# A change to a kernel

A Trainium2 kernel in raw Bass. Each change is traced through the code before it is run; then its result is given, and at the end why.

## The reference

~~~python
import numpy as np
import jax
import jax.numpy as jnp
def _softmax(x, axis=-1):
    return jax.nn.softmax(x, axis=axis)
def _gelu(x):
    return jax.nn.gelu(x, approximate=True)
def _silu(x):
    return jax.nn.silu(x)
def _sigmoid(x):
    return jax.nn.sigmoid(x)
def _layernorm(x, axis=-1, eps=1e-05):
    m = jnp.mean(x, axis=axis, keepdims=True)
    v = jnp.var(x, axis=axis, keepdims=True)
    return (x - m) / jnp.sqrt(v + eps)
def _scatter_add(tgt, idx, src, axis=0):
    return tgt.at[idx].add(src)
def _segment_sum(src, seg, n):
    return jax.ops.segment_sum(src, seg, n)
kernel_name = 'mk_adaln_ffn_d1_seqx_r2_d1fd78'
def setup_inputs(seed: int=0):
    np.random.seed(seed)
    _w = jnp.asarray
    def _rec_inputs():
        import jax
        import jax.numpy as jnp
        _rk = jax.random.key(seed)
        x = 7.22e-05 + 1 * jax.random.normal(jax.random.fold_in(_rk, 1), (8, 512, 1024), jnp.float32)
        _lenS = 512 - jax.random.randint(jax.random.fold_in(_rk, 7), (8,), 0, max(1, 512 // 4) + 1, jnp.int32)
        _lenS2 = 512 - jax.random.randint(jax.random.fold_in(_rk, 8), (8,), 0, max(1, 512 // 4) + 1, jnp.int32)
        cond_2048 = jax.random.bernoulli(jax.random.fold_in(_rk, 11), 0.8975, (8, 1024)).astype(jnp.float32)
        return (x, cond_2048)
    x, cond_2048 = _rec_inputs()
    def _L0_cond_setup():
        import jax, jax.numpy as jnp
        import numpy as np
        import math
        D_MODEL = 512
        NUM_HEAD = 16
        NEG_INF = -1e+30
        key = jax.random.key(seed)
        k_x, k_m, k_q, k_k, k_v = jax.random.split(key, 5)
        B, C, T = (4, D_MODEL, 1024)
        x = jax.random.normal(k_x, (B, C, T), dtype=jnp.float32)
        mask = (jax.random.uniform(k_m, (B, T)) < 0.9).astype(jnp.float32)
        limit = math.sqrt(6.0 / (C + C))
        Wq = jax.random.uniform(k_q, (C, C), minval=-limit, maxval=limit, dtype=jnp.float32)
        Wk = jax.random.uniform(k_k, (C, C), minval=-limit, maxval=limit, dtype=jnp.float32)
        Wv = jax.random.uniform(k_v, (C, C), minval=-limit, maxval=limit, dtype=jnp.float32)
        b = jnp.zeros((1,), dtype=jnp.float32)
        return {'x': x, 'mask': mask, 'Wq': Wq, 'Wk': Wk, 'Wv': Wv, 'b': b}
    _L0_cond_all = _L0_cond_setup()
    _L0_cond_in = {k: v for k, v in _L0_cond_all.items() if k in ('Wq', 'Wk', 'Wv', 'b')}
    del _L0_cond_all
    def _L0_ffn_setup():
        import jax, jax.numpy as jnp
        import numpy as np
        EPS = 1e-07
        def per_token_quant_int8(x, eps=EPS):
            absmax = jnp.max(jnp.abs(x), axis=-1, keepdims=True)
            scale = jnp.maximum(absmax, eps) / 127.0
            q = jnp.clip(jnp.round(x / scale), -128, 127).astype(jnp.int8)
            return (q, scale)
        key = jax.random.key(seed)
        k1, k2, k3, k4 = jax.random.split(key, 4)
        B, S, IN, OUT = (4, 2048, 1024, 1024)
        x = jax.random.normal(k1, (B, S, IN), dtype=jnp.float32)
        weight = jax.random.randint(k2, (OUT, IN), -127, 128, dtype=jnp.int32).astype(jnp.int8)
        w_scale = jax.random.uniform(k3, (OUT, 1), dtype=jnp.float32) * 0.01 + 0.0001
        bias = jax.random.normal(k4, (OUT,), dtype=jnp.float32)
        return {'x': x, 'weight': weight, 'w_scale': w_scale, 'bias': bias}
    _L0_ffn_all = _L0_ffn_setup()
    _L0_ffn_in = {k: v for k, v in _L0_ffn_all.items() if k in ('weight', 'w_scale', 'bias')}
    del _L0_ffn_all
    return {'x': x, 'cond_2048': cond_2048, 'L0_cond_Wq': _L0_cond_in['Wq'], 'L0_cond_Wk': _L0_cond_in['Wk'], 'L0_cond_Wv': _L0_cond_in['Wv'], 'L0_cond_b': _L0_cond_in['b'], 'L0_ffn_weight': _L0_ffn_in['weight'], 'L0_ffn_w_scale': _L0_ffn_in['w_scale'], 'L0_ffn_bias': _L0_ffn_in['bias']}
def reference(x, cond_2048, L0_cond_Wq, L0_cond_Wk, L0_cond_Wv, L0_cond_b, L0_ffn_weight, L0_ffn_w_scale, L0_ffn_bias):
    import jax
    import jax.numpy as jnp
    def _L0_cond_ref(x, mask, Wq, Wk, Wv, b):
        import jax, jax.numpy as jnp
        import numpy as np
        import math
        D_MODEL = 512
        NUM_HEAD = 16
        NEG_INF = -1e+30
        B, C, T = x.shape
        H = NUM_HEAD
        Dh = C // H
        def proj(W):
            y = jnp.einsum('oc,bct->bto', W, x)
            return y.reshape(B, T, H, Dh).transpose(0, 2, 1, 3)
        Q, K, V = (proj(Wq), proj(Wk), proj(Wv))
        att = jnp.einsum('bhqd,bhkd->bhqk', Q, K) * (1.0 / math.sqrt(Dh))
        att = att + b[0]
        m = mask[:, None, None, :]
        att = att * m + (1.0 - m) * NEG_INF
        att = jax.nn.softmax(att, axis=-1)
        y = jnp.einsum('bhqk,bhkd->bhqd', att, V)
        y = y.transpose(0, 2, 1, 3).reshape(B, T, C)
        return y.transpose(0, 2, 1)
    def _L0_ffn_ref(x, weight, w_scale, bias):
        import jax, jax.numpy as jnp
        import numpy as np
        EPS = 1e-07
        def per_token_quant_int8(x, eps=EPS):
            absmax = jnp.max(jnp.abs(x), axis=-1, keepdims=True)
            scale = jnp.maximum(absmax, eps) / 127.0
            q = jnp.clip(jnp.round(x / scale), -128, 127).astype(jnp.int8)
            return (q, scale)
        q, in_scale = per_token_quant_int8(x)
        acc = jnp.einsum('bsk,nk->bsn', q, weight, preferred_element_type=jnp.int32)
        out = acc.astype(jnp.float32) * in_scale * w_scale[:, 0] + bias
        return out.astype(jnp.float16)
    x = x + _L0_ffn_ref(_L0_cond_ref(x, cond_2048, L0_cond_Wq, L0_cond_Wk, L0_cond_Wv, L0_cond_b), L0_ffn_weight, L0_ffn_w_scale, L0_ffn_bias)
    return x
_drawn_inputs = setup_inputs
def setup_inputs(seed=0):
    import zlib
    import numpy as np
    out = dict(_drawn_inputs(seed))
    spreads = {}
    factors = {}
    for name, (base, spread) in spreads.items():
        noise = np.random.default_rng([zlib.crc32(name.encode()), seed]).standard_normal(out[name].shape)
        drawn = base * np.exp(spread * noise) if base else spread * noise
        out[name] = jnp.asarray(drawn.astype(out[name].dtype))
    for name, factor in factors.items():
        out[name] = (out[name] * factor).astype(out[name].dtype)
    return out
~~~

## The kernel

This version passes the check below. Parts that the changes do not touch are left out, as marked.

~~~python
from contextlib import ExitStack
import concourse.bass as bass
from concourse import mybir
ALU = mybir.AluOpType
ACT = mybir.ActivationFunctionType
AX_X = mybir.AxisListType.X
F32 = mybir.dt.float32
F32R = mybir.dt.float32r
BF16 = mybir.dt.bfloat16
F16 = mybir.dt.float16
I8 = mybir.dt.int8
I32 = mybir.dt.int32
P = 128
B, C, T = 8, 512, 1024
H, DH = 16, 32
GH = P // DH
G = H // GH
STEPS = B * G
CT = C // P
TT = T // P
N = 512
QH = T // N
NEG = -1e30
LIFT = 2.0 ** 33
EPS = 1e-07
MAGIC = 1.5 * 2.0 ** 23
ROW_BIAS = 3 * DH
ROW_MAX = ROW_BIAS + 2
ROWS = ROW_MAX + 2
UNITS = QH * TT * GH
PAIRS = GH * TT
CHUNK = PAIRS // 2
LOADS_K, LOADS_Q = 16 * 5, 16 * 3
RING = 8
PAIRS_OF_TILES = ((0, 1), (2, 3), (4, 5), (6, 7))
PAIRED = ((0, 2, 3), (0, 1, 2))
FIRST = 1
ADDED = ((2, 3, 5, 7), (6, 3, 5, 7))
ADDS = len(ADDED[0])
FREED = [{FIRST: 1, **{tile: k + 1 for k, tile in enumerate(added)}} for added in ADDED]
LAST = STEPS - 1
OWN = 20
EARLY = (UNITS - OWN) // 2
HALVES = 2 * PAIRS
BURST = 2 * GH
RINGS = 4
WARM_FIRST, WARM_LAST = 8, 20
TURN_1, SUMS_1, TURN_0, TURN_Q, FFN, SUMS_0 = 20, 27, 52, 55, 58, 59
SKEW = SUMS_1
EXTRAS = {TURN_1: ("turn",), SUMS_1: ("sums",), TURN_0: ("turn",), TURN_Q: ("turn_q",),
          FFN: ("ffn0", "ffn1"), SUMS_0: ("unused", "sums")}
USES = [(kind, t) for t in range(UNITS) for kind in ("max",) + EXTRAS.get(t, ())]
PLACE = {use: i for i, use in enumerate(USES)}
assert len(USES) % RINGS == 0
ROUND, INTS = 43, 51
SCORES = 3
MAX_ROWS = 16
GROUPS = 3 * TT
STAGES = 2 * CT
PROJECTED = GROUPS * B
def wait(eng, sem, value):
    if not isinstance(value, int) or value > 0:
        eng.wait_ge(sem, value)
def score_bank(s, t):
    if isinstance(s, int) and s == LAST and t > SKEW:
        return (t - SKEW - 1 + SCORES) % (SCORES + 1)
    return (t - (t > SKEW)) % SCORES
def score_before(s, t):
    earlier = [(i - UNITS, score_bank(None, i)) for i in range(UNITS)] + [(i, score_bank(s, i)) for i in range(t)]
    used = [i for i, bank in earlier if bank == score_bank(s, t)]
    return used[-1] if used else None
def max_of_slot(s, t):
    return (s + 1, (t - OWN) // 2) if t >= OWN else (s, (t + UNITS - OWN) // 2)
def has_max(t, ahead):
    return ahead or t < OWN
def load_q(eng, qk_d, q_stack, s, par, half, k, loaded):
    part = (0, 0, 1)[k]
    rows = qk_d[part][bass.ds(s * P, P), half * N:(half + 1) * N].rearrange("(h r) t -> r h t", h=GH)
    eng.dma_start(q_stack[par][k * DH:(k + 1) * DH, half, :, :].bitcast(F32), rows).then_inc(loaded[par], 16)
def load_k(eng, qk_d, k_stack, s, par, k, loaded):
    part = (2, 3, 2)[k]
    rows = qk_d[part][bass.ds(s * P, P), :].rearrange("(h r) t -> r h t", h=GH)
    eng.dma_start(k_stack[par][k * DH:(k + 1) * DH, :, :].bitcast(F32), rows).then_inc(loaded[par], 16)
def load_bias(eng, bias_d, k_stack, s, par, part, loaded):
    row = bias_d[part][bass.ds(s, 1), :].rearrange("o (h t) -> o h t", h=1).to_broadcast([1, GH, T])
    eng.dma_start(k_stack[par][ROW_BIAS + part:ROW_BIAS + part + 1, :, :].bitcast(F32), row).then_inc(loaded[par], 16)
def set_rows(nc, q_stack, k_stack, stack_set):
    nc.gpsimd.memset(k_stack[ROW_BIAS:ROWS, :, :].bitcast(F32), 1.0).then_inc(stack_set, 1)
    nc.gpsimd.memset(q_stack[ROW_BIAS:ROWS, :, :, :].bitcast(F32), LIFT).then_inc(stack_set, 1)
def row_max(pe, bank, q_stack, k_stack, par, pair, half, rowmax_done):
    chunk, h, qt = pair // CHUNK, pair // GH % GH, pair % GH
    pe.matmul(bank[:, :], q_stack[par][0:ROW_MAX, chunk, h, qt * P:(qt + 1) * P],
              k_stack[par][0:ROW_MAX, h, half * N:(half + 1) * N], start=True, stop=True).then_inc(rowmax_done, 1)
def reduce_max(nc, dve, bank, half_max, s, pair, half, rowmax_done, neg_max_done):
    dve.wait_ge(rowmax_done, HALVES * s + 2 * pair + half + 1)
    nc.vector.tensor_reduce(half_max[:, pair // CHUNK, pair % CHUNK, half:half + 1], bank[:, :],
                            AX_X, ALU.max, negate=True).then_inc(neg_max_done, 1)
def join_max(nc, dve, half_max, neg_max, s, chunk, neg_max_done, joined):
    dve.wait_ge(neg_max_done, HALVES * s + 2 * CHUNK * (chunk + 1))
    nc.vector.tensor_reduce(neg_max[:, chunk, :].rearrange("p (d c) -> p d c", d=2),
                            half_max[:, chunk, :, :].rearrange("p (o c) k -> p o c k", o=1).to_broadcast([P, 2, CHUNK, 2]),
                            AX_X, ALU.min).then_inc(joined, 1)
def turn_max(pe, buf, neg_max, ident, s, chunk, joined, maxT_done):
    pe.wait_ge(joined, 2 * s + chunk + 1)
    pe.transpose(buf[0:2 * CHUNK, 0:P], neg_max[:, chunk, :], ident[:, :]).then_inc(maxT_done, 1)
def high_max(nc, act, buf, max_parts, marks, s, chunk, maxT_done, max_rows, max_hi_done):
    act.wait_ge(maxT_done, 2 * s + chunk + 1)
    wait(act, max_rows[chunk], MAX_ROWS * s)
    nc.scalar.activation(max_parts[:, chunk, :], buf[0:2 * CHUNK, 0:P], ACT.Identity, scale=marks[:, 1:2]).then_inc(max_hi_done, 1)
def low_max(nc, dve, buf, max_parts, marks, s, chunk, max_hi_done, max_lo_done):
    dve.wait_ge(max_hi_done, 2 * s + chunk + 1)
    nc.vector.scalar_tensor_tensor(max_parts[:, chunk, :], buf[0:2 * CHUNK, 0:P], marks[:, 0:1],
                                   max_parts[:, chunk, :].bitcast(F32), ALU.mult, ALU.subtract).then_inc(max_lo_done, 1)
def store_max(sp, q_stack, max_parts, par, chunk, max_rows):
    dst = q_stack[par][ROW_MAX:ROW_MAX + 2, chunk, :, :]
    sp.dma_start(dst.bitcast(F32), max_parts[:, chunk, :].bitcast(F32)).then_inc(max_rows[chunk], 16)
def project(nc, x, mask, wqT, wkT, wvT, qk_d, v_d, bias_d, cond_b, fw, wT, ws_rep, fb_rep, w_scale, f_bias,
# ... lines 118 to 121 left out
    QHI, QLO, KHI, KLO = range(4)
    with ExitStack() as ctx:
        sb = lambda name, shape, dt: ctx.enter_context(nc.sbuf_tensor(name, shape, dt))
        sem = lambda name: sems.enter_context(nc.semaphore(name))
# ... lines 126 to 167 left out
        V_BANKS = tuple((bank + SCORES - TT) % SCORES for bank in range(SCORES))
        TURN_BANK = banks[7]
        TURN_AFTER = CHUNK + 2
        TURN_STORE = TURN_AFTER * 4 // (3 * CT)
# ... lines 172 to 175 left out
            def load_w(w):
                sp.wait_ge(w_lo_done, CT + w - 1)
                sp.dma_start(w_raw[:, :, :], weights[w].rearrange("(a p) o -> p a o", p=P)).then_inc(w_loaded, 16)
            def load_x(b, par):
                sp.wait_ge(x_lo_done, CT * b)
                sp.wait_ge(x_hi_done, CT * b)
                sp.dma_start(x_raw[:, :, :], x[bass.ds(b * C, C), :].rearrange("(a p) t -> p a t", p=P)).then_inc(x_loaded, 16)
                wait(sp, k_scaled_done, TT * (b - 1))
                sp.dma_start(mask_rep[:, par, :], mask[bass.ds(b, 1), :].to_broadcast([P, T])).then_inc(mask_loaded[par], 16)
# ... lines 185 to 242 left out
        def _(pe):
            def product(par, kind, i, k, bank):
                a, term = divmod(k, 3)
                wp, xp = ((w_hi, x_hi), (w_hi, x_lo), (w_lo, x_hi))[term]
                if kind < 2:
                    g, th = divmod(i, 2)
                    lhsT = wp[:, kind, a, g * P:(g + 1) * P]
                    rhs = xp[par][:, a, th * N:(th + 1) * N]
                else:
                    lhsT = xp[par][:, a, i * P:(i + 1) * P]
                    rhs = wp[:, kind, a, :]
                return pe.matmul(bank[:, :], lhsT, rhs, start=(k == 0), stop=(k == 3 * CT - 1))
            def batch(b, par, last=False):
                first = isinstance(b, int) and b == 0
                if first:
                    for a in range(CT):
# ... lines 259 to 264 left out
                        for i in range(TT):
                            for k in (3 * a + 1, 3 * a + 2):
                                mm = product(par, 0, i, k, banks[i])
                            if a == CT - 1:
                                mm.then_inc(proj_done, 1)
                for n in range(TT if first else 0, GROUPS - TT if last else GROUPS):
                    kind, i = divmod(n, TT)
                    if first and i == 0:
# ... lines 273 to 279 left out
                    elif kind == 1:
                        pe.wait_ge(q_lo_done, TT * b + i + 1)
                    else:
                        pe.wait_ge(k_scaled_done, TT * b + i + 1)
                    for k in range(3 * CT):
                        mm = product(par, kind, i, k, banks[i])
                    mm.then_inc(proj_done, 1)
                if last:
# ... lines 288 to 290 left out
                    for i in range(TT):
                        if i < len(V_BANKS):
                            pe.wait_ge(k_scaled_done, TT * b + V_BANKS[i] + 1)
                        else:
                            pe.wait_ge(v_done, TT * b + i - len(V_BANKS) + 1)
                        for k in range(3 * CT):
# ... lines 297 to 323 left out
        def _(act):
            def split_x(b, par):
                act.wait_ge(x_loaded, 16 * b)
                for a in range(CT):
                    if a == 0:
                        wait(act, proj_done, GROUPS * (b - 1))
                    nc.scalar.activation(x_hi[par][:, a, :], x_raw[:, a, :], ACT.Copy).then_inc(x_hi_done, 1)
# ... lines 331 to 337 left out
            def split_w(w):
                act.wait_ge(w_loaded, 16 * w)
                nc.scalar.activation(w_hi[:, w, :, :], w_raw[:, :, :], ACT.Copy).then_inc(w_hi_done, 1)
            split_w(1)
            def batch(b, par, last=False):
                for n in range(GROUPS):
# ... lines 344 to 353 left out
                    elif kind == 1:
                        act.wait_ge(k_scaled_done, TT * b + i + 1)
                        nc.scalar.activation(part_hi[:, slot, half], k_scaled[:, i % 2, :], ACT.Copy).then_inc(k_hi_done, 1)
                    else:
                        act.wait_ge(proj_done, GROUPS * b + n + 1)
                        wait(act, v_stored[i % 2], 16 * (b * TT // 2 + i // 2))
                        bank = banks[V_BANKS[i % len(V_BANKS)] if last else i]
                        nc.scalar.activation(v_out[:, i % 2, :], bank[:, :], ACT.Copy).then_inc(v_done, 1)
                        if last and i == TURN_STORE - 1:
# ... lines 363 to 378 left out
        def _(dve):
# ... lines 380 to 386 left out
            def split_w(w):
                dve.wait_ge(w_hi_done, CT + w)
                nc.vector.tensor_tensor(w_lo[:, w, :, :], w_raw[:, :, :], w_hi[:, w, :, :].bitcast(F32),
                                        ALU.subtract).then_inc(w_lo_done, 1)
            split_w(1)
            def batch(b, par):
# ... lines 393 to 400 left out
                for i in range(TT):
                    th = i % 2
                    if i == 0:
                        dve.wait_ge(mask_loaded[par], 16 * (b // 2 + 1) if isinstance(b, int) else 8 * (b - par) + 16)
                    dve.wait_ge(proj_done, GROUPS * b + TT + i + 1)
                    wait(dve, k_lo_done, TT * b + i - 1)
# ... lines 407 to 442 left out
        def _(pool):
# ... lines 444 to 447 left out
            def split_x(b, par):
                for a in range(CT):
                    pool.wait_ge(x_hi_done, CT * b + a + 1)
                    nc.gpsimd.tensor_tensor(x_lo[par][:, a, :], x_raw[:, a, :], x_hi[par][:, a, :].bitcast(F32),
                                            ALU.subtract).then_inc(x_lo_done, 1)
            def batch(b, par, last=False):
                if last:
# ... lines 455 to 457 left out
                    pool.wait_ge(stack_set, 2)
                else:
                    split_x(b + 1, 1 - par)
                for i in range(TT):
# ... lines 462 to 473 left out
def attend(nc, x, qk_d, v_d, bias_d, fw, ws_rep, fb_rep, out,
# ... lines 475 to 478 left out
    with ExitStack() as ctx:
        sb = lambda name, shape, dt: ctx.enter_context(nc.sbuf_tensor(name, shape, dt))
        sem = lambda name: sems.enter_context(nc.semaphore(name))
# ... lines 482 to 484 left out
        sums_turned = sb("sums_turned", [P, N // DH, DH], F32)
        recips = sb("recips", [P, N // DH], F32)
        factor = sb("factor", [P, 2, N], F32)
        y = sb("y", [P, T], F32)
        q_int = sb("q_int", [P, T], BF16)
        qT = sb("qT", [P, TT, P], BF16)
        absmax = sb("absmax", [P, 2], F32)
        floor = sb("floor", [P, 1], F32)
        scale = sb("scale", [P, 1], F32)
        inv_scale = sb("inv_scale", [P, 1], F32)
        prod = sb("prod", [P, 2, N], F32)
        half16 = sb("half16", [P, 2, N], F16)
        ident16 = sb("ident16", [P, P], BF16)
        ones = sb("ones", [P, DH], F32)
        magic = sb("magic", [P, 2], F32)
        score = banks[0:SCORES]
        score = score + [ring[PLACE["unused", SUMS_0] % RINGS]]
        pv = banks[7]
        res = v_out[:, :, :].rearrange("p a c -> p (a c)")
        const_set = sem("const_set")
        ident16_set = sem("ident16_set")
        zeroed = sem("zeroed")
        res_loaded = sem("res_loaded")
        out_stored = sem("out_stored")
        score_done = sem("score_done")
        pv_done = sem("pv_done")
        sum_done = sem("sum_done")
        qT_done = sem("qT_done")
        ffn_done = sem("ffn_done")
        exp_done = sem("exp_done")
        y_raw_done = sem("y_raw_done")
        sums_out = sem("sums_out")
        qT_out = sem("qT_out")
        recip_done = sem("recip_done")
        factor_done = sem("factor_done")
        y_done = sem("y_done")
        absmax_done = sem("absmax_done")
        floor_done = sem("floor_done")
        scale_done = sem("scale_done")
        inv_done = sem("inv_done")
        rounded = sem("rounded")
        q_done = sem("q_done")
        prod_done = sem("prod_done")
        acc_done = sem("acc_done")
        pair_begun = sem("pair_begun")
        pair_done = [sem(f"pair_done{i}") for i in range(len(PAIRS_OF_TILES))]
        half_done = sem("half_done")
        last_rounded = sem("last_rounded")
        last_q_done = sem("last_q_done")
        last_half_done = sem("last_half_done")
        last_res_done = sem("last_res_done")
        res_done = sem("res_done")
        def halves_before(s, half):
            return QH * s + half
        def pairs_before(s, half, i):
            return s * sum(i in paired for paired in PAIRED) + half * (i in PAIRED[0])
        def ring_of(use):
            return ring[PLACE[use] % RINGS]
        def all_steps(eng, body):
            body(0, 0, prev=False)
            body(1, 1)
            body(2, 0)
            with eng.Fori(1, STEPS // 2 - 2) as pair:
                body(2 * pair + 1, 1)
                body(2 * pair + 2, 0)
            body(STEPS - 3, 1)
            body(STEPS - 2, 0)
            body(STEPS - 1, 1, ahead=False)
        def uses(s, par):
            return (s - par) // 2 + 1
        @block.sync
        def _(sp):
            def store_out(s, half):
                sp.wait_ge(res_done, 2 * s + half + 1)
                sp.dma_start(out[bass.ds(s * P, P), half * N:(half + 1) * N],
                             res[:, half * N:(half + 1) * N]).then_inc(out_stored, 16)
            def step(s, par, prev=True, ahead=True):
                first = isinstance(s, int) and s == 0
                second = not isinstance(s, int) or s >= 2
                if ahead and not first:
                    sp.wait_ge(score_done, UNITS * s)
                    for part in range(2):
                        load_bias(sp, bias_d, k_stack, s + 1, 1 - par, part, k_loaded)
                    for k in range(3):
                        load_k(sp, qk_d, k_stack, s + 1, 1 - par, k, k_loaded)
                if second:
                    store_out(s - 2, 0)
                sp.wait_ge(max_lo_done, 2 * s + 2)
                store_max(sp, q_stack, max_parts, par, 1, max_rows)
                if ahead:
                    for k in range(3):
                        load_q(sp, qk_d, q_stack, s + 1, 1 - par, 1, k, q2_loaded)
                    if first:
                        for i in range(2):
                            sp.wait_ge(v_stored[i], 16 * B * TT // 2)
                    wait(sp, pv_done, QH * TT * s)
                    sp.dma_start(v_in[:, 1 - par, :, :], v_d[bass.ds(s + 1, 1)].rearrange("o p a c -> (o p) a c")).then_inc(v_loaded[1 - par], 16)
                if not isinstance(s, int) or s + 2 < STEPS:
                    sp.wait_ge(score_done, UNITS * s + UNITS // 2)
                    for k in range(3):
                        load_q(sp, qk_d, q_stack, s + 2, par, 0, k, q1_loaded)
                if ahead:
                    sp.wait_ge(max_lo_done, 2 * s + 3)
                    store_max(sp, q_stack, max_parts, 1 - par, 0, max_rows)
            sp.wait_ge(proj_done, PROJECTED)
            for k in range(3):
                load_q(sp, qk_d, q_stack, 1, 1, 0, k, q1_loaded)
            for k in range(3):
                load_k(sp, qk_d, k_stack, 1, 1, k, k_loaded)
            sp.wait_ge(stack_set, 3)
            for part in range(2):
                load_bias(sp, bias_d, k_stack, 1, 1, part, k_loaded)
            all_steps(sp, step)
# ... lines 598 to 606 left out
        def _(pe):
            def taken(s, use):
                kind, t = use
                if kind == "unused":
                    return False
                if not isinstance(s, int):
                    return True
                if kind == "max":
                    return 0 <= max_of_slot(s, t)[0] < STEPS
                if use == ("turn", TURN_0):
                    return 0 <= s < LAST
                if use in (("turn", TURN_1), ("sums", SUMS_0)):
                    return 0 <= s < STEPS
                return 0 <= s - 1 < STEPS
            def wait_ring(s, use):
                kind, t = use
# ... lines 623 to 625 left out
                elif kind == "sums":
                    pe.wait_ge(sums_out, 2 * s + (t == SUMS_0))
                elif kind == "turn":
                    pe.wait_ge(max_lo_done, 2 * s + (2 if t == TURN_1 else 3))
                elif kind == "turn_q":
                    pe.wait_ge(qT_out, s)
                else:
                    pe.wait_ge(prod_done, 2 * s - (kind == "ffn0"))
            def take_ring(s, use):
                if isinstance(s, int) and s == 0 and PLACE[use] < RINGS:
                    pe.wait_ge(neg_max_done, 2 * EARLY)
                else:
                    back, i = s, PLACE[use] - RINGS
                    while True:
                        if i < 0:
                            back, i = back - 1, i + len(USES)
                        if taken(back, USES[i]):
                            break
                        i -= RINGS
                    wait_ring(back, USES[i])
                return ring_of(use)
            def scores(s, par, t):
                half, kt, h = t // (TT * GH), t // GH % TT, t % GH
                if isinstance(s, int) and s == 0 and t < SCORES:
                    pe.wait_ge(v_done, B * TT - SCORES + 1 + t)
                if t % (UNITS // 2) == 0:
                    pe.wait_ge(max_rows[half], MAX_ROWS * (s + 1))
                if score_before(s, t) is None:
                    pe.wait_ge(neg_max_done, HALVES * STEPS)
                else:
                    wait(pe, exp_done, UNITS * s + score_before(s, t) + 1)
                pe.matmul(score[score_bank(s, t)][:, :], k_stack[par][0:ROWS, h, kt * P:(kt + 1) * P],
                          q_stack[par][0:ROWS, half, h, :], start=True, stop=True).then_inc(score_done, 1)
            def next_max(s, par, t):
                own, pair = max_of_slot(s, t)
                stack = 1 - par if t >= OWN else par
                if t % 2 == 0:
                    if isinstance(own, int) and (own, pair) == (1, 0):
                        pe.wait_ge(stack_set, 4)
                    if pair == 0:
                        pe.wait_ge(k_loaded[stack], LOADS_K * uses(own, stack))
                        pe.wait_ge(q1_loaded[stack], LOADS_Q * uses(own, stack))
                    if pair == CHUNK:
                        pe.wait_ge(q2_loaded[stack], LOADS_Q * uses(own, stack))
                row_max(pe, take_ring(s, ("max", t)), q_stack, k_stack, stack, pair, t % 2, rowmax_done)
            def weigh(s, par, kt):
                half = kt // TT
                pe.wait_ge(exp_done, UNITS * s + GH * (kt + 1))
                if kt == 0:
                    pe.wait_ge(v_loaded[par], 16 * uses(s, par))
                if kt % TT == 0:
                    wait(pe, y_raw_done, 2 * s + half)
                for h in range(GH):
                    mm = pe.matmul(pv[h * DH:(h + 1) * DH, :], v_in[:, par, kt % TT, h * DH:(h + 1) * DH],
                                   probs[:, kt % RING, h, :], start=(kt % TT == 0), stop=(kt % TT == TT - 1))
                mm.then_inc(pv_done, 1)
            def sum_rows(s, half, buf):
                if isinstance(s, int) and (s, half) == (0, 0):
                    pe.wait_ge(const_set, 3)
                pe.wait_ge(acc_done, ADDS * halves_before(s, half) + ADDS)
                for h in range(GH):
                    mm = pe.matmul(buf[h * DH:(h + 1) * DH, 0:N], ones[:, :], acc[:, half, h, :], start=True, stop=True)
                mm.then_inc(sum_done, 1)
            def sum_tile(tile, buf, start=False, stop=False):
                if tile == PAIRS_OF_TILES[0][1]:
                    pe.wait_ge(pair_done[0], 16 * QH * STEPS)
                else:
                    pe.wait_ge(exp_done, UNITS * LAST + GH * (TT + tile + 1))
                for h in range(GH):
                    mm = pe.matmul(buf[h * DH:(h + 1) * DH, 0:N], ones[:, :], probs[:, tile, h, :], start=start, stop=stop)
                if stop:
                    mm.then_inc(sum_done, 1)
            def turn_q(s):
                if isinstance(s, int) and s == 0:
                    pe.wait_ge(ident16_set, 1)
                    pe.wait_ge(fw_done, 1)
                pe.wait_ge(q_done, s + 1)
                if isinstance(s, int) and s == LAST:
                    pe.wait_ge(last_q_done, 1)
                buf16 = take_ring(s + 1, ("turn_q", TURN_Q))[:, :].bitcast(BF16)
                for tt in range(TT):
                    tr = pe.transpose(buf16[:, tt * P:(tt + 1) * P], q_int[:, tt * P:(tt + 1) * P], ident16[:, :])
                tr.then_inc(qT_done, 1)
            def ffn(s):
                pe.wait_ge(qT_out, s + 1)
                for half in range(2):
                    buf = take_ring(s + 1, (f"ffn{half}", FFN))
                    cols = slice(half * N, (half + 1) * N)
                    for tt in range(TT):
                        mm = pe.matmul(buf[:, :], qT[:, tt, :], fw[:, tt, cols], start=(tt == 0), stop=(tt == TT - 1))
                    mm.then_inc(ffn_done, 1)
            def step(s, par, prev=True, ahead=True):
                for t in range(UNITS):
                    scores(s, par, t)
                    if has_max(t, ahead):
                        next_max(s, par, t)
                    if t == GH - 1 and prev:
                        for kt in (QH * TT - 2, QH * TT - 1):
                            weigh(s - 1, 1 - par, kt)
                    if t == FFN and prev:
                        ffn(s - 1)
                    if t % BURST == GH - 1 and t > GH:
                        for kt in (t // GH - 2, t // GH - 1):
                            weigh(s, par, kt)
                    if t == TURN_1:
                        turn_max(pe, take_ring(s, ("turn", t)), neg_max, ident, s, 1, joined, maxT_done)
                    if t == SUMS_1 and prev:
                        sum_rows(s - 1, 1, take_ring(s, ("sums", t)))
                    if t == TURN_0 and ahead:
                        turn_max(pe, take_ring(s, ("turn", t)), neg_max, ident, s + 1, 0, joined, maxT_done)
                    if t == TURN_Q and prev:
                        turn_q(s - 1)
                    if t == SUMS_0 and ahead:
                        sum_rows(s, 0, take_ring(s, ("sums", t)))
                    if not ahead and t == UNITS - 13:
                        last_sums = take_ring(STEPS, ("sums", SUMS_1))
                        sum_tile(2, last_sums, start=True)
                    if not ahead and t == UNITS - 5:
                        for tile in (3, 4, 5):
                            sum_tile(tile, last_sums)
                    if not ahead and t == UNITS - 1:
                        sum_rows(s, 0, take_ring(s, ("sums", SUMS_0)))
                        for kt in (QH * TT - 2, QH * TT - 1):
                            weigh(s, par, kt)
                        for tile in (6, 7, 1):
                            sum_tile(tile, last_sums, stop=tile == 1)
                        for i in range(WARM_LAST):
                            pe.matmul(score[0][:, :], k_stack[par][0:ROWS, 0, 0:P], q_stack[par][0:ROWS, 1, 0, :], start=True, stop=True)
            for s in range(STEPS):
                step(s, s % 2, prev=s > 0, ahead=s < LAST)
            turn_q(LAST)
            ffn(LAST)
        @block.scalar
        def _(act):
            def exps(s, t):
                half, kt, h = t // (TT * GH), t // GH % TT, t % GH
                if h == 0:
                    wait(act, pv_done, QH * TT * s + t // GH - RING + 1)
                    before = halves_before(s, half) - 1
                    if kt in FREED[1 - half]:
                        wait(act, acc_done, ADDS * before + FREED[1 - half][kt])
                    else:
                        wait(act, pair_done[kt // 2], 16 * pairs_before(s, half, kt // 2))
                act.wait_ge(score_done, UNITS * s + t + 1)
                nc.scalar.activation(probs[:, kt, h, :], score[score_bank(s, t)][:, :], ACT.Exp).then_inc(exp_done, 1)
            def take_y(s, half):
                act.wait_ge(pv_done, QH * TT * s + (half + 1) * TT)
                wait(act, y_done, 2 * (s - 1) + half + 1)
                nc.scalar.activation(y_raw[:, half, :], pv[:, :], ACT.Copy).then_inc(y_raw_done, 1)
            def round_rows(s, cols=slice(0, T)):
                if s == 0:
                    act.wait_ge(const_set, 3)
                act.wait_ge(inv_done, s + 1)
                nc.scalar.activation(y[:, cols], y[:, cols], ACT.Identity, bias=magic[:, 0:1], scale=inv_scale[:, 0:1]).then_inc(rounded, 1)
            def make_ints(s, cols=slice(0, T)):
                act.wait_ge(rounded, s + 1)
                wait(act, qT_done, s)
                nc.scalar.activation(q_int[:, cols], y[:, cols], ACT.Identity, bias=magic[:, 1:2]).then_inc(q_done, 1)
            def store_out(s, half):
                act.wait_ge(res_done, 2 * s + half + 1)
                act.dma_start(out[s * P:(s + 1) * P, half * N:(half + 1) * N],
                              res[:, half * N:(half + 1) * N]).then_inc(out_stored, 16)
            def load_res(s):
                wait(act, out_stored, 32 * s)
                act.dma_start(res[:, :], x[s * P:(s + 1) * P, :]).then_inc(res_loaded, 16)
            def step(s, prev=True, ahead=True):
                for t in range(UNITS):
                    exps(s, t)
                    if t == GH - 1 and prev:
                        take_y(s - 1, 1)
                    if t == TURN_1:
                        high_max(nc, act, ring_of(("turn", t)), max_parts, marks, s, 1, maxT_done, max_rows, max_hi_done)
                    if t == UNITS // 2 + GH - 1:
                        take_y(s, 0)
                    if t == ROUND and prev:
                        round_rows(s - 1)
                    if t == INTS and prev:
                        make_ints(s - 1)
                        if s >= 2:
                            store_out(s - 2, 1)
                    if t == SUMS_0 and prev:
                        load_res(s - 1)
                    if t == TURN_0 and ahead:
                        high_max(nc, act, ring_of(("turn", t)), max_parts, marks, s + 1, 0, maxT_done, max_rows, max_hi_done)
            for i in range(2):
                act.wait_ge(part_stored[i], 16 * B * STAGES)
# ... lines 812 to 814 left out
            make_ints(LAST, slice(0, N))
        @block.vector
        def _(dve):
            dve.wait_ge(proj_done, PROJECTED)
            for i in range(2):
                dve.wait_ge(part_stored[i], 16 * B * STAGES)
            nc.vector.memset(ones[:, :], 1.0).then_inc(const_set, 1)
            nc.vector.memset(magic[:, 0:1], MAGIC).then_inc(const_set, 1)
            nc.vector.memset(magic[:, 1:2], -MAGIC).then_inc(const_set, 1)
            def recip(s, half, buf):
                dve.wait_ge(sum_done, 2 * s + half + 1)
                wait(dve, recip_done, 2 * s + half)
                nc.vector.transpose(sums_turned[:, :, :].rearrange("p b c -> p (b c)"), buf[:, 0:N]).then_inc(sums_out, 1)
                dve.wait_ge(sums_out, 2 * s + half + 1)
                wait(dve, factor_done, 2 * s + half)
                nc.vector.reciprocal(recips[:, :], sums_turned[:, :, 0]).then_inc(recip_done, 1)
            def spread(s, half):
                dve.wait_ge(recip_done, 2 * s + half + 1)
                wait(dve, y_done, 2 * (s - 1) + half + 1)
                nc.vector.transpose(factor[:, half, :].rearrange("p (b c) -> p b c", c=DH),
                                    recips[:, :].rearrange("p (b o) -> p b o", o=1).to_broadcast([P, N // DH, DH])).then_inc(factor_done, 1)
            def take_absmax(s, half):
                dve.wait_ge(y_done, 2 * s + half + 1)
                nc.vector.tensor_reduce(absmax[:, half:half + 1], y[:, half * N:(half + 1) * N], AX_X, ALU.max,
                                        apply_absolute_value=True).then_inc(absmax_done, 1)
            def take_floor(s):
                dve.wait_ge(absmax_done, 2 * s + 1)
                nc.vector.tensor_scalar(floor[:, :], absmax[:, 0:1], EPS, None, ALU.max).then_inc(floor_done, 1)
            def scales(s):
                dve.wait_ge(absmax_done, 2 * s + 2)
                dve.wait_ge(floor_done, s + 1)
                wait(dve, prod_done, 2 * s)
                nc.vector.tensor_scalar(scale[:, :], absmax[:, 1:2], floor[:, 0:1], 1.0 / 127.0, ALU.max, ALU.mult).then_inc(scale_done, 1)
                dve.wait_ge(scale_done, s + 1)
                nc.vector.reciprocal(inv_scale[:, :], scale[:, :]).then_inc(inv_done, 1)
            def normalise_last():
                dve.wait_ge(factor_done, 2 * STEPS)
                dve.wait_ge(pv_done, QH * TT * STEPS)
                dve.wait_ge(q_done, LAST)
                nc.vector.tensor_tensor(y[:, N:2 * N], pv[:, :], factor[:, 1, :], ALU.mult).then_inc(y_done, 1)
            def round_last():
                dve.wait_ge(inv_done, STEPS)
                nc.vector.tensor_scalar(y[:, N:2 * N], y[:, N:2 * N], inv_scale[:, 0:1], MAGIC, ALU.mult, ALU.add).then_inc(last_rounded, 1)
                dve.wait_ge(last_rounded, 1)
                dve.wait_ge(qT_done, LAST)
                nc.vector.tensor_scalar(q_int[:, N:2 * N], y[:, N:2 * N], -MAGIC, None, ALU.add).then_inc(last_q_done, 1)
            def finish_last():
                dve.wait_ge(prod_done, 2 * STEPS)
                dve.wait_ge(res_done, 2 * LAST)
                nc.vector.tensor_tensor(half16[:, 1, :], prod[:, 1, :], fb_rep[:, N:2 * N], ALU.add).then_inc(last_half_done, 1)
                dve.wait_ge(last_half_done, 1)
                dve.wait_ge(res_loaded, 16 * STEPS)
                nc.vector.tensor_tensor(res[:, N:2 * N], res[:, N:2 * N], half16[:, 1, :], ALU.add).then_inc(last_res_done, 1)
            def take_qT(s):
                dve.wait_ge(qT_done, s + 1)
                wait(dve, ffn_done, 2 * s)
                nc.vector.tensor_copy(qT[:, :, :].rearrange("p a b -> p (a b)"), ring_of(("turn_q", TURN_Q))[:, :].bitcast(BF16)[:, 0:T]).then_inc(qT_out, 1)
            def scale_product(s, half):
                dve.wait_ge(ffn_done, 2 * s + half + 1)
                wait(dve, half_done, 2 * (s - 1) + half + 1)
                nc.vector.scalar_tensor_tensor(prod[:, half, :], ring_of((f"ffn{half}", FFN))[:, :], scale[:, 0:1],
                                               ws_rep[:, half * N:(half + 1) * N], ALU.mult, ALU.mult).then_inc(prod_done, 1)
            def step(s, par, prev=True, ahead=True):
                for t in range(UNITS):
                    if has_max(t, ahead):
                        own, pair = max_of_slot(s, t)
                        reduce_max(nc, dve, ring_of(("max", t)), half_max, own, pair, t % 2, rowmax_done, neg_max_done)
                    if t == OWN - 1:
                        join_max(nc, dve, half_max, neg_max, s, 1, neg_max_done, joined)
                    if t == GH - 1 and prev:
                        spread(s - 1, 0)
                    if t == TURN_1 - 1 and prev:
                        take_absmax(s - 1, 0)
                        take_floor(s - 1)
                    if t == TURN_1:
                        low_max(nc, dve, ring_of(("turn", t)), max_parts, marks, s, 1, max_hi_done, max_lo_done)
                    if t == SUMS_1 and prev:
                        recip(s - 1, 1, ring_of(("sums", t)))
                    if t == SUMS_1 + 4 and prev:
                        spread(s - 1, 1)
                    if t == ROUND - 4 and prev:
                        take_absmax(s - 1, 1)
                        scales(s - 1)
                    if t == OWN + 2 * CHUNK - 1 and ahead:
                        join_max(nc, dve, half_max, neg_max, s + 1, 0, neg_max_done, joined)
                    if t == TURN_0 and ahead:
                        low_max(nc, dve, ring_of(("turn", t)), max_parts, marks, s + 1, 0, max_hi_done, max_lo_done)
                    if t == TURN_Q and prev:
                        take_qT(s - 1)
                    if t == FFN and prev:
                        for half in range(2):
                            scale_product(s - 1, half)
                    if t == SUMS_0 and ahead:
                        recip(s, 0, ring_of(("sums", t)))
            for s in range(STEPS):
                step(s, s % 2, prev=s > 0, ahead=s < LAST)
            recip(LAST, 0, ring_of(("sums", SUMS_0)))
            spread(LAST, 0)
            take_absmax(LAST, 0)
            take_floor(LAST)
            recip(LAST, 1, ring_of(("sums", SUMS_1)))
            spread(LAST, 1)
            normalise_last()
            take_absmax(LAST, 1)
            scales(LAST)
            round_last()
            take_qT(LAST)
            for half in range(2):
                scale_product(LAST, half)
            finish_last()
        @block.gpsimd
        def _(pool):
            pool.wait_ge(proj_done, PROJECTED)
# ... lines 928 to 935 left out
            def begin_pair(s, half, i):
                a, b = PAIRS_OF_TILES[i]
                pool.wait_ge(pv_done, QH * TT * s + half * TT + b + 1)
                if a > b:
                    pool.wait_ge(exp_done, UNITS * s + GH * (half * TT + a + 1))
                pool.sem_inc(pair_begun, 1)
                pool.dma_start(probs[:, b, :, :], probs[:, a, :, :], accum_op=ALU.add).then_inc(pair_done[i], 16)
            def add(s, half, k):
                tile = ADDED[half][k]
                if tile % 2 == 1 and tile // 2 in PAIRED[half]:
                    pool.wait_ge(pair_done[tile // 2], 16 * (pairs_before(s, half, tile // 2) + 1))
                else:
                    pool.wait_ge(exp_done, UNITS * s + GH * (half * TT + tile + 1))
                if k == 0:
                    pool.wait_ge(pair_done[0], 16 * (halves_before(s, half) + 1))
                    wait(pool, sum_done, halves_before(s, half) - 1)
                    first = probs[:, FIRST, :, :]
                else:
                    pool.wait_ge(acc_done, ADDS * halves_before(s, half) + k)
                    first = acc[:, half, :, :]
                nc.gpsimd.tensor_tensor(acc[:, half, :, :], first, probs[:, tile, :, :], ALU.add).then_inc(acc_done, 1)
            def normalise(s, half):
                pool.wait_ge(factor_done, 2 * s + half + 1)
                pool.wait_ge(y_raw_done, 2 * s + half + 1)
                if half == 0:
                    wait(pool, q_done, s)
                nc.gpsimd.tensor_tensor(y[:, half * N:(half + 1) * N], y_raw[:, half, :], factor[:, half, :],
                                        ALU.mult).then_inc(y_done, 1)
            def add_bias(s, half):
                pool.wait_ge(prod_done, 2 * s + half + 1)
                nc.gpsimd.tensor_tensor(half16[:, half, :], prod[:, half, :], fb_rep[:, half * N:(half + 1) * N],
                                        ALU.add).then_inc(half_done, 1)
            def add_residual(s, half):
                cols = slice(half * N, (half + 1) * N)
                pool.wait_ge(half_done, 2 * s + half + 1)
                pool.wait_ge(res_loaded, 16 * (s + 1))
                nc.gpsimd.tensor_tensor(res[:, cols], res[:, cols], half16[:, half, :], ALU.add).then_inc(res_done, 1)
# ... lines 973 to 1010 left out
def program(nc, x, mask, wqT, wkT, wvT, cond_b, wT, w_scale, f_bias, out):
    x = x.rearrange("b c t -> (b c) t")
    out = out.rearrange("b c t -> (b c) t")
    qk_d = [nc.dram_tensor(f"qk_part{i}", [B * C, T], F32, kind="Internal").ap() for i in range(4)]
    v_d = nc.dram_tensor("v_steps", [STEPS, P, TT, P], F32, kind="Internal").ap()
    bias_d = [nc.dram_tensor(f"bias_part{i}", [STEPS, T], F32, kind="Internal").ap() for i in range(2)]
    with ExitStack() as ctx:
        fw = ctx.enter_context(nc.sbuf_tensor("fw", [P, TT, T], BF16))
        ws_rep = ctx.enter_context(nc.sbuf_tensor("ws_rep", [P, T], F32))
        fb_rep = ctx.enter_context(nc.sbuf_tensor("fb_rep", [P, T], F32))
        q_stack = [ctx.enter_context(nc.sbuf_tensor(f"q_stack{i}", [P, QH, GH, N], F32R)) for i in range(2)]
        k_stack = [ctx.enter_context(nc.sbuf_tensor(f"k_stack{i}", [P, GH, T], F32R)) for i in range(2)]
        half_max = ctx.enter_context(nc.sbuf_tensor("half_max", [P, 2, CHUNK, 2], F32))
        neg_max = ctx.enter_context(nc.sbuf_tensor("neg_max", [P, 2, 2 * CHUNK], F32))
        max_parts = ctx.enter_context(nc.sbuf_tensor("max_parts", [2 * CHUNK, 2, P], F32R))
        marks = ctx.enter_context(nc.sbuf_tensor("marks", [2 * CHUNK, 2], F32))
        ident = ctx.enter_context(nc.sbuf_tensor("ident", [P, P], F32))
        v_out = ctx.enter_context(nc.sbuf_tensor("v_out", [P, 2, C], F32))
        v_in = ctx.enter_context(nc.sbuf_tensor("v_in", [P, 2, TT, P], F32))
        score = [ctx.enter_context(nc.psum_tensor(f"score{i}", [P, N], F32)) for i in range(SCORES)]
        ring = [ctx.enter_context(nc.psum_tensor(f"ring{i}", [P, N], F32)) for i in range(RINGS)]
        pv = ctx.enter_context(nc.psum_tensor("pv", [P, N], F32))
        banks = score + ring + [pv]
        stack_set, rowmax_done, neg_max_done, ident_set, joined, maxT_done, max_hi_done, max_lo_done, proj_done, v_done, fw_done = (
            ctx.enter_context(nc.semaphore(name)) for name in
            ("stack_set", "rowmax_done", "neg_max_done", "ident_set", "joined", "maxT_done", "max_hi_done", "max_lo_done",
             "proj_done", "v_done", "fw_done"))
        k_loaded, q1_loaded, q2_loaded, max_rows, v_stored, v_loaded, part_stored = (
            [ctx.enter_context(nc.semaphore(f"{name}{i}")) for i in range(2)]
# ... lines 1040 to 1048 left out
def kernel(x, cond_2048, L0_cond_Wq, L0_cond_Wk, L0_cond_Wv, L0_cond_b, L0_ffn_weight, L0_ffn_w_scale, L0_ffn_bias):
# ... lines 1050 to 1060 left out
    for name, a in laid_out.items():
        a = np.ascontiguousarray(a)
        arrays[name] = a
        aps.append(nc.dram_tensor(name, a.shape, mybir.dt.from_np(a.dtype), kind="ExternalInput").ap())
    aps.append(nc.dram_tensor("out", (B, C, T), F32, kind="ExternalOutput").ap())
    program(nc, *aps)
    r = run_bass_kernel_spmd(nc, [arrays], core_ids=[0])
    return r.results[0]["out"]
~~~

## The check

Each version is built for the chip and then run in the instruction-level simulator with its race detector on. The run must end, and the outputs must be finite and agree with the reference within bounds. A version can fail by a data race, a semaphore race, a deadlock, NaN or inf, wrong values, a read of memory that it has not written, or a refusal by the build. The simulator fills memory that was never written with NaN and refuses most reads of bytes that still belong to an earlier tile.

## Change 1, to the kernel above

~~~diff
--- before.py
+++ after.py
@@ -45,7 +45,7 @@
 BURST = 2 * GH
 RINGS = 4
 WARM_FIRST, WARM_LAST = 8, 20
-TURN_1, SUMS_1, TURN_0, TURN_Q, FFN, SUMS_0 = 20, 27, 52, 55, 58, 59
+TURN_1, SUMS_1, TURN_0, TURN_Q, FFN, SUMS_0 = 20, 27, 52, 54, 58, 59
 SKEW = SUMS_1
 EXTRAS = {TURN_1: ("turn",), SUMS_1: ("sums",), TURN_0: ("turn",), TURN_Q: ("turn_q",),
           FFN: ("ffn0", "ffn1"), SUMS_0: ("unused", "sums")}
~~~

### Trace

1. The diff has one hunk. `TURN_Q` goes from 55 to 54. Through `EXTRAS`, `USES` and `PLACE` it moves the ("turn_q", t) entry, the PSUM ring bank of turn_q and of max 55, and the slots at which PE runs `turn_q(s - 1)` and DVE runs `take_qT(s - 1)`. No shape or semaphore changes.

2. Recounting `USES`: max t sits at place t up to 20, turn 21, max 21 at 22, max 27 at 28, sums 29, max 28 at 30, max 52 at 54, turn 55, max 53 at 56, max 54 at 57. Before, max 55 was 58 and turn_q was 59. Now turn_q is 58 and max 55 is 59. Then max 56 to 58 are 60 to 62, ffn0 63, ffn1 64, max 59 65, unused 66, sums 67, max 63 71. The length stays 72, so `assert len(USES) % RINGS == 0` holds. Banks change only here: turn_q goes from ring[3] to ring[2], and max 55 from ring[2] to ring[3].

3. Does turn_q at slot 54 wait on something issued later? PE waits for `q_done >= s + 1` with s being the previous step. ACT runs `make_ints` at INTS = 51, after exp 51, and needs `rounded` from slot 43 and `inv_done` from DVE slot 39. PE has already issued the score for 51 by slot 54. DVE runs reduce 54, then `take_qT`, then reduce 55, the same order as the places. No cycle appears.

4. Reuse in a middle step, s = 5. turn_q (58) looks back to place 54, max 52, whose reduction is on DVE; the wait_ring line for max is left out. Max 55 (59) looks back to place 55, turn at TURN_0, with `max_lo_done >= 2 * s + 3` = 13, given by DVE slot 52. Max 58 (62) looks back to turn_q and waits `qT_out >= 5`, given by `take_qT(4)` at slot 54. ffn0 (63) looks back to max 55. The ordinary steps close. In s = 0 turn_q is not taken and the walk continues.

5. Does anything else use ring[2]? `score = score + [ring[PLACE["unused", SUMS_0] % RINGS]]` gives ring[66 % 4] = ring[2] as score[3]. `score_bank` returns `(t - SKEW - 1 + SCORES) % (SCORES + 1)` = (t - 25) % 4 in step LAST = 31 for t > 27. That is bank 3 at t = 28, 32, ..., 48, 52, 56, 60. Under the old place turn_q used ring[3], apart from this bank; now both share ring[2].

6. Is the sharing ordered in step 31? At t = 52 PE writes score 52 into ring[2]. At t = 53 it needs exp 49, and at t = 54, bank 1, it needs exp 50. The weigh at t = 51 asks only for exps through 47. Then `turn_q(30)` waits `q_done >= 31`. ACT increments that in `make_ints(30)` at slot 51, before it runs exp 52. No wait up to here covers exp 52.

7. Could `take_ring(31, ("turn_q", 54))` supply it? It walks places 54, 50, ..., 22, whose maxima have slots of at least 20 and belong to step 32, so `taken` is false. It stops at place 18, max 18, which concerns a reduction and not an exp. `unused` returns False, so the walk never represents score[3]. The transposes into ring[2] therefore have no order against `nc.scalar.activation(probs..., score[3][:, :], ACT.Exp)` of exp 52. They can also overwrite score 52 before it is read.

8. Second place: at t = 56 `scores` waits for `exp_done` of `score_before` = 52 and writes ring[2]. DVE `take_qT(30)` reads ring[2] after `qT_done`. PE waits for `qT_out` at 31 only in `ffn(30)`, slot 58; max 58 is absent in the last step. So score 56 can write under the DVE read. The Trainium skill's PSUM page says two engines on the same bank and quadrant at once raise a collision, and the hardware does not arbitrate.

9. The final `turn_q(31)` waits for `q_done >= 32` and for `qT_out >= 31`, and its ACT predecessor follows all the exps, so it closes. sums at places 29 and 67 are banks 1 and 3, and the ffn banks are 3 and 0, away from ring[2].

10. Weighing: steps 0 to 30 should run through. In step 31 two unordered accesses to ring[2] exist regardless of timing, the first being the turn_q transposes against exp 52. Wrong values may follow, but the unordered access is met with them or before. The forecast is a data race.

Verdict before the run: it fails with a data race (chance of passing: 3 in 100).

### Result

The version produced NaN or inf.

~~~text
NonfiniteError: dt.float32@ring2_set:[[512, 128], [1, 512]]_acted has 420 nonfinite elements, 0.640869140625%
~~~

## Trying a fix

Steps 5 to 7 found it: `ring2` is `score[3]`, and 420 of its 128 by 512 words, read as F32 by ACT's exp, are nonfinite once bf16 transposes land there. Restoring turn_q's place 59, hence ring[3], removes this and step 8's overlap without extra waits.

~~~diff
--- before.py
+++ after.py
@@ -48,5 +48,5 @@
 TURN_1, SUMS_1, TURN_0, TURN_Q, FFN, SUMS_0 = 20, 27, 52, 54, 58, 59
 SKEW = SUMS_1
-EXTRAS = {TURN_1: ("turn",), SUMS_1: ("sums",), TURN_0: ("turn",), TURN_Q: ("turn_q",),
+EXTRAS = {TURN_1: ("turn",), SUMS_1: ("sums",), TURN_0: ("turn",), TURN_Q + 1: ("turn_q",),
           FFN: ("ffn0", "ffn1"), SUMS_0: ("unused", "sums")}
 USES = [(kind, t) for t in range(UNITS) for kind in ("max",) + EXTRAS.get(t, ())]
@@ -703,5 +703,5 @@
                 if isinstance(s, int) and s == LAST:
                     pe.wait_ge(last_q_done, 1)
-                buf16 = take_ring(s + 1, ("turn_q", TURN_Q))[:, :].bitcast(BF16)
+                buf16 = take_ring(s + 1, ("turn_q", TURN_Q + 1))[:, :].bitcast(BF16)
                 for tt in range(TT):
                     tr = pe.transpose(buf16[:, tt * P:(tt + 1) * P], q_int[:, tt * P:(tt + 1) * P], ident16[:, :])
@@ -869,5 +869,5 @@
                 dve.wait_ge(qT_done, s + 1)
                 wait(dve, ffn_done, 2 * s)
-                nc.vector.tensor_copy(qT[:, :, :].rearrange("p a b -> p (a b)"), ring_of(("turn_q", TURN_Q))[:, :].bitcast(BF16)[:, 0:T]).then_inc(qT_out, 1)
+                nc.vector.tensor_copy(qT[:, :, :].rearrange("p a b -> p (a b)"), ring_of(("turn_q", TURN_Q + 1))[:, :].bitcast(BF16)[:, 0:T]).then_inc(qT_out, 1)
             def scale_product(s, half):
                 dve.wait_ge(ffn_done, 2 * s + half + 1)
~~~

Turn_q still runs at slot 54, but its place is 59 and its bank ring[3]; max 55 returns to place 58 and ring[2], so `score[3]` is apart again. Turn_q now runs before max 55, against place order, yet the two banks differ and each bank keeps its own order. `USES` stays at 72. The residual risk is a left-out line that names the old key or relies on strict place order; a pass is likely. Chance of passing: 92 in 100.

The patched version passed the check.

The run confirms that the nonfinite values are gone once turn_q is back in ring[3]; the patched version was not run on a chip. The try is wrong that the 420 words are nonfinite as read: a word that packs two bf16 integers of size at most 127 is finite as F32, and the nonfinite elements are the exponentials that ACT makes of such words. The patch cures the fault with no added order. It gives up the changed place and banks and keeps slot 54. Waits for exp 52 in `turn_q(30)` and for `take_qT(30)` before score 56 would be another place to mend. No hunk was tested alone.

## Why change 1 failed

The deciding rule comes from the code: a rewrite of a bank must be ordered after the bank's last reader, and `take_ring` knows only readers of uses that are `taken`. Before the change, the lines were protected by the bank itself: from slot 28 of step 31, ring[2] served only as `score[3]`. A chip could be harmed: the order is open, and the PSUM page says simultaneous access to one bank and quadrant collides without arbitration.

The trace in hindsight. Steps 5 to 7 reached the real fault, and step 7 even says the transposes "can also overwrite score 52 before it is read". Step 10 went wrong: "the unordered access is met with them or before" assumed that the race report precedes any value check. It never followed the overwritten bytes into `ACT.Exp`. The printed code showed the consequence: `q_int` holds integers up to 127, the eight transposes fill all 1024 bf16 places of the bank through `bitcast(BF16)`, and a pair whose high half is 89 or more, read as F32, overflows the exponential. ACT also has `store_out(s - 2, 1)` between `make_ints` and exp 52, which gives the transposes room to land first.

Step 8's second fault is real in the code: score 56 waits for exp 52, not for `take_qT(30)`. The patched version does not have it, since the turned q lies in ring[3] and ffn0, the next use of that bank, comes after the wait for `qT_out`. The bank and place counts hold.

To carry over. When a slot constant shifts places in a PSUM ring, recompute which bank each use gets and compare it with banks borrowed under an alias that the ring's wait walk skips. Then follow the overwriting bits through the reader: integers packed as bf16 and read as F32 by an exponential can give inf before a race is reported.
